# Transformer layer with grouped-query causal attention and top-2 routed LoRA projection

A Trainium2 kernel in Tile, and a series of changes to it. Each change is traced through the code, then its result is given.

The kernel holds all weights in SBUF and walks the sixteen 128-row tiles of `x`, four to a batch. For each tile `qkv` normalizes, projects and rotates, `attention` computes the causal softmax and its product with `v`, `attention_out` applies the output projection, and `ffn` adds the routed LoRA term to the base projection and stores the result. The Tensor engine does the matmuls and transposes into PSUM, the Vector and Scalar engines empty PSUM and do most of the normalizations, the comparisons and the exponentials, and GpSimd does some SBUF-only products, the power in the layer norm and the residual additions. Loads and stores go through `nc.sync`. Tiles come from pools in which a tag has a fixed number of slots, and the semaphores between engines are generated from each tile's writes and reads.

## The reference

~~~python
import numpy as np
import jax
import jax.numpy as jnp
def _softmax(x, axis=-1):
    return jax.nn.softmax(x, axis=axis)
def _gelu(x):
    return jax.nn.gelu(x, approximate=True)
def _silu(x):
    return jax.nn.silu(x)
def _sigmoid(x):
    return jax.nn.sigmoid(x)
def _layernorm(x, axis=-1, eps=1e-05):
    m = jnp.mean(x, axis=axis, keepdims=True)
    v = jnp.var(x, axis=axis, keepdims=True)
    return (x - m) / jnp.sqrt(v + eps)
def _scatter_add(tgt, idx, src, axis=0):
    return tgt.at[idx].add(src)
def _segment_sum(src, seg, n):
    return jax.ops.segment_sum(src, seg, n)
kernel_name = 'mk_sandwich_d1_jaxref_r4_15874d'
def setup_inputs(seed: int=0):
    np.random.seed(seed)
    _w = jnp.asarray
    def _L0_attn_setup():
        import jax, jax.numpy as jnp
        import numpy as np
        import math
        D_MODEL = 1024
        NUM_HEADS = 32
        NUM_KV_HEADS = 8
        HEAD_DIM = D_MODEL // NUM_HEADS
        GROUP = NUM_HEADS // NUM_KV_HEADS
        SEQ_LEN = 512
        BATCH = 2
        ROPE_THETA = 10000.0
        def apply_rope(x, start_pos=0):
            b, h, s, hd = x.shape
            inv_freq = 1.0 / ROPE_THETA ** (jnp.arange(0, hd, 2, dtype=jnp.float32) / hd)
            pos = jnp.arange(start_pos, start_pos + s, dtype=jnp.float32)
            ang = pos[:, None] * inv_freq[None, :]
            cos = jnp.cos(ang).astype(x.dtype)
            sin = jnp.sin(ang).astype(x.dtype)
            xr = x[..., 0::2]
            xi = x[..., 1::2]
            out_r = xr * cos - xi * sin
            out_i = xr * sin + xi * cos
            return jnp.stack([out_r, out_i], axis=-1).reshape(b, h, s, hd)
        key = jax.random.key(seed)
        ks = jax.random.split(key, 5)
        qkv_dim = HEAD_DIM * (NUM_HEADS + 2 * NUM_KV_HEADS)
        scale = 1.0 / math.sqrt(D_MODEL)
        return {'x': jax.random.normal(ks[0], (BATCH, SEQ_LEN, D_MODEL), jnp.float32), 'w_qkv': jax.random.normal(ks[1], (qkv_dim, D_MODEL), jnp.float32) * scale, 'b_qkv': jax.random.normal(ks[2], (qkv_dim,), jnp.float32) * 0.01, 'w_o': jax.random.normal(ks[3], (D_MODEL, D_MODEL), jnp.float32) * scale, 'b_o': jax.random.normal(ks[4], (D_MODEL,), jnp.float32) * 0.01}
    _L0_attn_in = _L0_attn_setup()
    def _L0_ffn_setup():
        import jax, jax.numpy as jnp
        import numpy as np
        B, S, D_IN, D_OUT = (2, 512, 1024, 1024)
        E, K, R = (8, 2, 16)
        SCALING = 32.0 / 16.0
        key = jax.random.key(seed)
        ks = jax.random.split(key, 6)
        x = jax.random.normal(ks[0], (B, S, D_IN), dtype=jnp.float32)
        gate_w = jax.random.normal(ks[1], (E, D_IN), dtype=jnp.float32) * 0.02
        base_w = jax.random.normal(ks[2], (D_OUT, D_IN), dtype=jnp.float32) * 0.02
        base_b = jax.random.normal(ks[3], (D_OUT,), dtype=jnp.float32) * 0.02
        lora_A = jax.random.normal(ks[4], (E, R, D_IN), dtype=jnp.float32) * 0.02
        lora_B = jax.random.normal(ks[5], (E, D_OUT, R), dtype=jnp.float32) * 0.02
        return {'x': x, 'gate_w': gate_w, 'base_w': base_w, 'base_b': base_b, 'lora_A': lora_A, 'lora_B': lora_B}
    _L0_ffn_in = _L0_ffn_setup()
    _d = {'L0_attn_x': _L0_attn_in['x'], 'L0_attn_w_qkv': _L0_attn_in['w_qkv'], 'L0_attn_b_qkv': _L0_attn_in['b_qkv'], 'L0_attn_w_o': _L0_attn_in['w_o'], 'L0_attn_b_o': _L0_attn_in['b_o'], 'L0_ffn_gate_w': _L0_ffn_in['gate_w'], 'L0_ffn_base_w': _L0_ffn_in['base_w'], 'L0_ffn_base_b': _L0_ffn_in['base_b'], 'L0_ffn_lora_A': _L0_ffn_in['lora_A'], 'L0_ffn_lora_B': _L0_ffn_in['lora_B']}
    _x0 = _d['L0_attn_x']
    _d['L0_attn_x'] = jax.random.normal(jax.random.fold_in(jax.random.key(seed), 1), (4, 512, 1024), dtype=_x0.dtype)
    del _x0
    return _d
def reference(L0_attn_x, L0_attn_w_qkv, L0_attn_b_qkv, L0_attn_w_o, L0_attn_b_o, L0_ffn_gate_w, L0_ffn_base_w, L0_ffn_base_b, L0_ffn_lora_A, L0_ffn_lora_B):
    def _L0_attn_ref(x, w_qkv, b_qkv, w_o, b_o):
        import jax, jax.numpy as jnp
        import numpy as np
        import math
        D_MODEL = 1024
        NUM_HEADS = 32
        NUM_KV_HEADS = 8
        HEAD_DIM = D_MODEL // NUM_HEADS
        GROUP = NUM_HEADS // NUM_KV_HEADS
        SEQ_LEN = 512
        BATCH = 2
        ROPE_THETA = 10000.0
        def apply_rope(x, start_pos=0):
            b, h, s, hd = x.shape
            inv_freq = 1.0 / ROPE_THETA ** (jnp.arange(0, hd, 2, dtype=jnp.float32) / hd)
            pos = jnp.arange(start_pos, start_pos + s, dtype=jnp.float32)
            ang = pos[:, None] * inv_freq[None, :]
            cos = jnp.cos(ang).astype(x.dtype)
            sin = jnp.sin(ang).astype(x.dtype)
            xr = x[..., 0::2]
            xi = x[..., 1::2]
            out_r = xr * cos - xi * sin
            out_i = xr * sin + xi * cos
            return jnp.stack([out_r, out_i], axis=-1).reshape(b, h, s, hd)
        bs, seq_len, d_model = x.shape
        qkv = x @ w_qkv.T + b_qkv
        q_dim = NUM_HEADS * HEAD_DIM
        kv_dim = NUM_KV_HEADS * HEAD_DIM
        q, k, v = jnp.split(qkv, [q_dim, q_dim + kv_dim], axis=-1)
        q = q.reshape(bs, seq_len, NUM_HEADS, HEAD_DIM).transpose(0, 2, 1, 3)
        k = k.reshape(bs, seq_len, NUM_KV_HEADS, HEAD_DIM).transpose(0, 2, 1, 3)
        v = v.reshape(bs, seq_len, NUM_KV_HEADS, HEAD_DIM).transpose(0, 2, 1, 3)
        q = apply_rope(q, 0)
        k = apply_rope(k, 0)
        k = jnp.repeat(k, GROUP, axis=1)
        v = jnp.repeat(v, GROUP, axis=1)
        scores = jnp.einsum('bhqd,bhkd->bhqk', q, k) / math.sqrt(HEAD_DIM)
        causal = jnp.tril(jnp.ones((seq_len, seq_len), dtype=bool))
        scores = jnp.where(causal[None, None, :, :], scores, jnp.float32(-1e+20))
        attn = jax.nn.softmax(scores, axis=-1)
        out = jnp.einsum('bhqk,bhkd->bhqd', attn, v)
        out = out.transpose(0, 2, 1, 3).reshape(bs, seq_len, d_model)
        return out @ w_o.T + b_o
    def _L0_ffn_ref(x, gate_w, base_w, base_b, lora_A, lora_B):
        import jax, jax.numpy as jnp
        import numpy as np
        B, S, D_IN, D_OUT = (2, 512, 1024, 1024)
        E, K, R = (8, 2, 16)
        SCALING = 32.0 / 16.0
        gate_logits = jnp.einsum('bsd,ed->bse', x, gate_w)
        weights, selected = jax.lax.top_k(gate_logits, K)
        weights = jax.nn.softmax(weights.astype(jnp.float32), axis=2).astype(x.dtype)
        result = jnp.einsum('bsd,od->bso', x, base_w) + base_b
        w_full = jnp.sum(jax.nn.one_hot(selected, E, dtype=x.dtype) * weights[..., None], axis=2)
        low = jnp.einsum('bsd,erd->ebsr', x, lora_A)
        lora_out = jnp.einsum('ebsr,eor,bse->bso', low, lora_B, w_full)
        result = result + SCALING * lora_out
        return result
    x = L0_attn_x
    x = x + _layernorm(_L0_attn_ref(_layernorm(x, axis=-1), L0_attn_w_qkv, L0_attn_b_qkv, L0_attn_w_o, L0_attn_b_o), axis=-1)
    x = x + _layernorm(_L0_ffn_ref(_layernorm(x, axis=-1), L0_ffn_gate_w, L0_ffn_base_w, L0_ffn_base_b, L0_ffn_lora_A, L0_ffn_lora_B), axis=-1)
    return x
~~~

## The kernel

This version passes the check below.

~~~python
import math
from contextlib import ExitStack
import concourse.bass as bass
import concourse.tile as tile
from concourse import mybir
from concourse.masks import make_causal_mask, make_identity
from concourse._compat import with_exitstack
F32 = mybir.dt.float32
AF = mybir.ActivationFunctionType
ALU = mybir.AluOpType
AX = mybir.AxisListType
P = 128
HEADS, KV_HEADS, HD = 32, 8, 32
GROUP = HEADS // KV_HEADS
E, R = 8, 16
LORA_SCALE = 2.0
EPS = 1e-5
MASKED = -1e30
@with_exitstack
def kernel_body(
    ctx: ExitStack,
    tc: tile.TileContext,
    x: bass.AP,
    w_qkv: bass.AP,
    b_qkv: bass.AP,
    w_o: bass.AP,
    b_o: bass.AP,
    w_gl: bass.AP,
    w_base: bass.AP,
    b_base: bass.AP,
    w_lora: bass.AP,
    rope: bass.AP,
    out: bass.AP,
):
    nc = tc.nc
    NT, D = x.shape
    S = rope.shape[0]
    NQ = S // P
    ND = D // P
    QKV = w_qkv.shape[1]
    KVD = KV_HEADS * HD
    GL = E + E * R
    PSUM = bass.MemoryType.PSUM
    QSCALE = 1.0 / math.sqrt(HD)
    const = ctx.enter_context(tc.tile_pool(name="const", bufs=1))
    xpool = ctx.enter_context(tc.tile_pool(name="xpool", bufs=3))
    wide = ctx.enter_context(tc.tile_pool(name="wide", bufs=2))
    acts = ctx.enter_context(tc.tile_pool(name="acts", bufs=3))
    ropes = ctx.enter_context(tc.tile_pool(name="ropes", bufs=1))
    qpool = ctx.enter_context(tc.tile_pool(name="qpool", bufs=2))
    kvpool = ctx.enter_context(tc.tile_pool(name="kvpool", bufs=1))
    soft = ctx.enter_context(tc.tile_pool(name="soft", bufs=4))
    small = ctx.enter_context(tc.tile_pool(name="small", bufs=4))
    ps_sc = ctx.enter_context(tc.tile_pool(name="ps_sc", bufs=2, space=PSUM))
    ps_t = ctx.enter_context(tc.tile_pool(name="ps_t", bufs=2, space=PSUM))
    ps_acc = ctx.enter_context(tc.tile_pool(name="ps_acc", bufs=2, space=PSUM))
    ident = const.tile([P, P], F32, name="ident")
    make_identity(nc, ident)
    cmask = const.tile([P, P], F32, name="cmask")
    make_causal_mask(nc, cmask, MASKED)
    earlier = const.tile([P, E, E], F32, name="earlier")
    nc.gpsimd.memset(earlier, 1.0)
    nc.gpsimd.affine_select(
        out=earlier,
        in_=earlier,
        compare_op=ALU.is_gt,
        fill=0.0,
        base=0,
        pattern=[[1, E], [-1, E]],
        channel_multiplier=0,
    )
    neg_half = const.tile([P, 1], F32, name="neg_half")
    nc.gpsimd.memset(neg_half, -0.5)
    def load_x(t):
        x_sb = xpool.tile([P, D], F32, tag="x", name=f"x_{t}")
        nc.sync.dma_start(out=x_sb, in_=x[t * P : (t + 1) * P, :])
        return x_sb
    x_next = load_x(0)
    wqkv_sb = const.tile([P, ND, QKV], F32, name="wqkv_sb")
    for c in range(ND):
        nc.sync.dma_start(out=wqkv_sb[:, c, :], in_=w_qkv[c * P : (c + 1) * P, :])
    rope_sb = const.tile([P, NQ, 2, HD], F32, name="rope_sb")
    nc.sync.dma_start(out=rope_sb, in_=rope.rearrange("(i p) a d -> p i a d", p=P))
    bqkv_sb = const.tile([P, QKV], F32, name="bqkv_sb")
    nc.sync.dma_start(out=bqkv_sb, in_=b_qkv.broadcast_to([P, QKV]))
    wo_sb = const.tile([P, ND, D], F32, name="wo_sb")
    for c in range(ND):
        nc.sync.dma_start(out=wo_sb[:, c, :], in_=w_o[c * P : (c + 1) * P, :])
    bo_sb = const.tile([P, D], F32, name="bo_sb")
    nc.sync.dma_start(out=bo_sb, in_=b_o.broadcast_to([P, D]))
    wgl_sb = const.tile([P, ND, GL], F32, name="wgl_sb")
    nc.sync.dma_start(out=wgl_sb, in_=w_gl.rearrange("(c p) e -> p c e", p=P))
    wbase_sb = const.tile([P, ND, D], F32, name="wbase_sb")
    for c in range(ND):
        nc.sync.dma_start(out=wbase_sb[:, c, :], in_=w_base[c * P : (c + 1) * P, :])
    wlora_sb = const.tile([P, D], F32, name="wlora_sb")
    nc.sync.dma_start(out=wlora_sb, in_=w_lora)
    bbase_sb = const.tile([P, D], F32, name="bbase_sb")
    nc.sync.dma_start(out=bbase_sb, in_=b_base.broadcast_to([P, D]))
    def layernorm(dst, src, name):
        stats = small.tile([P, D // 512, 6], F32, tag="stats", name=f"stats_{name}")
        for h in range(D // 512):
            nc.vector.bn_stats(out=stats[:, h, :], in_=src[:, h * 512 : (h + 1) * 512])
        mv = small.tile([P, 2], F32, tag="mv", name=f"mv_{name}")
        nc.vector.bn_aggr(out=mv, in_=stats)
        veps = small.tile([P, 1], F32, tag="veps", name=f"veps_{name}")
        nc.vector.tensor_scalar_add(veps, mv[:, 1:2], EPS)
        rstd = small.tile([P, 1], F32, tag="rstd", name=f"rstd_{name}")
        nc.gpsimd.tensor_tensor(out=rstd, in0=veps, in1=neg_half, op=ALU.pow)
        nc.vector.tensor_scalar(dst, src, mv[:, 0:1], rstd, ALU.subtract, ALU.mult)
    def transposed(src, name):
        dst = acts.tile([P, ND, P], F32, tag="actT", name=f"T_{name}")
        for h in range(ND // 4):
            pt = ps_t.tile([P, 4, P], F32, tag="pt", name=f"pt_{name}_{h}")
            for c in range(4):
                at = (4 * h + c) * P
                nc.tensor.transpose(pt[:, c, :], src[:, at : at + P], ident)
            nc.scalar.copy(dst[:, 4 * h : 4 * h + 4, :], pt)
        return dst
    def project(lhsT, w_sb, at, n, name, last=None):
        acc = ps_acc.tile([P, 512], F32, tag="acc", name=f"acc_{name}")
        for c in range(ND):
            nc.tensor.matmul(
                acc[:, :n],
                lhsT=lhsT[:, c, :],
                rhs=w_sb[:, c, at : at + n],
                start=(c == 0),
                stop=(c == ND - 1 and last is None),
            )
        if last is not None:
            nc.tensor.matmul(
                acc[:, :n], lhsT=last[0], rhs=last[1][:, at : at + n], start=False, stop=True
            )
        return acc
    def rotated(acc, b_at, n, i, name):
        nh = n // HD
        raw = ropes.tile([P, 512], F32, tag="raw", bufs=2, name=f"raw_{name}")
        nc.vector.tensor_add(raw[:, :n], acc[:, :n], bqkv_sb[:, b_at : b_at + n])
        turn = ropes.tile([P, 512], F32, tag="turn", name=f"turn_{name}")
        raw3, turn3 = (a[:, :n].rearrange("p (h d) -> p h d", d=HD) for a in (raw, turn))
        half = HD // 2
        for a, b in ((0, half), (half, 0)):
            sin = rope_sb[:, i, 1, a : a + half].unsqueeze(1).to_broadcast([P, nh, half])
            nc.vector.tensor_tensor(
                out=turn3[:, :, a : a + half], in0=raw3[:, :, b : b + half], in1=sin, op=ALU.mult
            )
        cos = rope_sb[:, i, 0, :].unsqueeze(1).to_broadcast([P, nh, HD])
        nc.gpsimd.tensor_tensor(out=raw3, in0=raw3, in1=cos, op=ALU.mult)
        nc.vector.tensor_add(raw[:, :n], raw[:, :n], turn[:, :n])
        return raw
    def qkv(t, i, x_sb, kT, v):
        xn = wide.tile([P, D], F32, tag="wide", name=f"xn_{t}")
        layernorm(xn, x_sb, f"1_{t}")
        xnT = transposed(xn, f"xn_{t}")
        acc = project(xnT, wqkv_sb, D, 2 * KVD, f"kv_{t}")
        nc.vector.tensor_add(
            v[:, i, :], acc[:, KVD : 2 * KVD], bqkv_sb[:, D + KVD : D + 2 * KVD]
        )
        k = rotated(acc, D, KVD, i, f"k_{t}")
        pt = ps_t.tile([P, 4, P], F32, tag="pt", name=f"pt_k_{t}")
        for c in range(KVD // P):
            nc.tensor.transpose(pt[:, c, :], k[:, c * P : (c + 1) * P], ident)
        nc.scalar.copy(kT[:, :, i * P : (i + 1) * P], pt[:, : KVD // P, :])
        qT = qpool.tile([P, ND, P], F32, tag="qT", name=f"qT_{t}")
        for h in range(D // 512):
            acc = project(xnT, wqkv_sb, h * 512, 512, f"q_{t}_{h}")
            q = rotated(acc, h * 512, 512, i, f"q_{t}_{h}")
            pt = ps_t.tile([P, 4, P], F32, tag="pt", name=f"pt_q_{t}_{h}")
            for c in range(4):
                nc.tensor.transpose(pt[:, c, :], q[:, c * P : (c + 1) * P], ident)
            nc.scalar.activation(qT[:, 4 * h : 4 * h + 4, :], pt, AF.Copy, scale=QSCALE)
        return qT
    def attention(t, i, qT, kT, v):
        n = (i + 1) * P
        aT = acts.tile([P, ND, P], F32, tag="actT", name=f"aT_{t}")
        for c in range(ND):
            kt = c // GROUP
            av = ps_acc.tile([P, 512], F32, tag="acc", name=f"av_{t}_{c}")
            for pair in range(2):
                nm = f"{t}_{c}_{pair}"
                sc = ps_sc.tile([P, 2, 512], F32, tag="sc", name=f"sc_{nm}")
                for a in range(2):
                    rows = slice((2 * pair + a) * HD, (2 * pair + a + 1) * HD)
                    nc.tensor.matmul(
                        sc[:, a, :n],
                        lhsT=qT[rows, c, :],
                        rhs=kT[rows, kt, :n],
                        start=True,
                        stop=True,
                    )
                diag = sc[:, :, i * P : n]
                nc.vector.tensor_tensor(
                    out=diag,
                    in0=diag,
                    in1=cmask.unsqueeze(1).to_broadcast([P, 2, P]),
                    op=ALU.add,
                )
                nmax = small.tile([P, 2], F32, tag="nmax", name=f"nmax_{nm}")
                nc.vector.tensor_reduce(nmax, sc[:, :, :n], AX.X, ALU.max, negate=True)
                pr = [
                    soft.tile([P, 512], F32, tag="pr", name=f"pr_{nm}_{a}") for a in range(2)
                ]
                total = small.tile([P, 2], F32, tag="total", name=f"total_{nm}")
                for a in range(2):
                    nc.scalar.activation(
                        pr[a][:, :n],
                        sc[:, a, :n],
                        AF.Exp,
                        bias=nmax[:, a : a + 1],
                        accum_out=total[:, a : a + 1],
                    )
                rtot = small.tile([P, 2], F32, tag="rtot", name=f"rtot_{nm}")
                nc.vector.reciprocal(rtot, total)
                for a in range(2):
                    r = 2 * pair + a
                    nc.gpsimd.tensor_scalar(
                        pr[a][:, :n], pr[a][:, :n], rtot[:, a : a + 1], 1.0, ALU.mult, ALU.mult
                    )
                    pt = ps_t.tile([P, 4, P], F32, tag="pt", name=f"pt_p_{nm}_{a}")
                    for j in range(i + 1):
                        nc.tensor.transpose(pt[:, j, :], pr[a][:, j * P : (j + 1) * P], ident)
                    prT = soft.tile([P, NQ, P], F32, tag="prT", bufs=3, name=f"prT_{nm}_{a}")
                    if a == 0:
                        nc.vector.tensor_copy(prT[:, : i + 1, :], pt[:, : i + 1, :])
                    else:
                        nc.scalar.copy(prT[:, : i + 1, :], pt[:, : i + 1, :])
                    g = kt * GROUP + r
                    for j in range(i + 1):
                        nc.tensor.matmul(
                            av[r * HD : (r + 1) * HD, :P],
                            lhsT=v[:, j, g * HD : (g + 1) * HD],
                            rhs=prT[:, j, :],
                            start=(j == 0),
                            stop=(j == i),
                        )
            nc.vector.tensor_copy(aT[:, c, :], av[:, :P])
        return aT
    def add_normed(x_sb, y, name):
        layernorm(y, y, name)
        nc.gpsimd.tensor_tensor(out=x_sb, in0=x_sb, in1=y, op=ALU.add)
    def attention_out(t, x_sb, aT):
        o = wide.tile([P, D], F32, tag="wide", name=f"o_{t}")
        for h in range(D // 512):
            cols = slice(h * 512, (h + 1) * 512)
            acc = project(aT, wo_sb, h * 512, 512, f"o_{t}_{h}")
            nc.vector.tensor_add(o[:, cols], acc, bo_sb[:, cols])
        add_normed(x_sb, o, f"2_{t}")
    def gate(t, logits_ps):
        lg = small.tile([P, E], F32, tag="lg", name=f"lg_{t}")
        nc.vector.tensor_copy(lg, logits_ps)
        nmax = small.tile([P, 1], F32, tag="gmax", name=f"gmax_{t}")
        nc.vector.tensor_reduce(nmax, lg, AX.X, ALU.max, negate=True)
        own = lg.unsqueeze(2).to_broadcast([P, E, E])
        other = lg.unsqueeze(1).to_broadcast([P, E, E])
        above = small.tile([P, E, E], F32, tag="above", bufs=1, name=f"above_{t}")
        nc.vector.tensor_tensor(out=above, in0=other, in1=own, op=ALU.is_gt)
        tied = small.tile([P, E, E], F32, tag="tied", bufs=1, name=f"tied_{t}")
        nc.vector.tensor_tensor(out=tied, in0=other, in1=own, op=ALU.is_equal)
        nc.vector.tensor_tensor(out=tied, in0=tied, in1=earlier, op=ALU.mult)
        nc.vector.tensor_tensor(out=above, in0=above, in1=tied, op=ALU.add)
        rank = small.tile([P, E], F32, tag="rank", name=f"rank_{t}")
        nc.vector.tensor_reduce(rank, above, AX.X, ALU.add)
        ex = small.tile([P, E], F32, tag="ex", name=f"ex_{t}")
        nc.scalar.activation(ex, lg, AF.Exp, bias=nmax)
        w = small.tile([P, E], F32, tag="w", name=f"w_{t}")
        total = small.tile([P, 1], F32, tag="gtot", name=f"gtot_{t}")
        nc.vector.scalar_tensor_tensor(
            w, rank, 2.0, ex, ALU.is_lt, ALU.mult, accum_out=total
        )
        nc.vector.reciprocal(total, total)
        nc.vector.tensor_scalar(w, w, total, LORA_SCALE, ALU.mult, ALU.mult)
        return w
    def ffn(t, x_sb):
        h = wide.tile([P, D], F32, tag="wide", name=f"h_{t}")
        layernorm(h, x_sb, f"3_{t}")
        hT = transposed(h, f"h_{t}")
        gl = project(hT, wgl_sb, 0, GL, f"gl_{t}")
        w = gate(t, gl[:, :E])
        low = small.tile([P, E, R], F32, tag="low", bufs=1, name=f"low_{t}")
        nc.vector.tensor_tensor(
            out=low,
            in0=gl[:, E:GL].rearrange("p (e r) -> p e r", r=R),
            in1=w.unsqueeze(2).to_broadcast([P, E, R]),
            op=ALU.mult,
        )
        pt = ps_t.tile([P, 4, P], F32, tag="pt", name=f"pt_low_{t}")
        nc.tensor.transpose(pt[:, 0, :], low.rearrange("p e r -> p (e r)"), ident)
        lowT = small.tile([P, P], F32, tag="lowT", bufs=1, name=f"lowT_{t}")
        nc.scalar.copy(lowT, pt[:, 0, :])
        f = wide.tile([P, D], F32, tag="wide", name=f"f_{t}")
        for n in range(D // 512):
            cols = slice(n * 512, (n + 1) * 512)
            acc = project(hT, wbase_sb, n * 512, 512, f"f_{t}_{n}", last=(lowT, wlora_sb))
            nc.vector.tensor_add(f[:, cols], acc, bbase_sb[:, cols])
        add_normed(x_sb, f, f"4_{t}")
        nc.sync.dma_start(out=out[t * P : (t + 1) * P, :], in_=x_sb)
    kT = v = None
    for t in range(NT // P):
        i = t % NQ
        if i == 0:
            kT = kvpool.tile([P, KVD // P, S], F32, tag="kT", name=f"kT_{t}")
            v = kvpool.tile([P, NQ, KVD], F32, tag="v", name=f"v_{t}")
        x_sb = x_next
        qT = qkv(t, i, x_sb, kT, v)
        if t + 1 < NT // P:
            x_next = load_x(t + 1)
        aT = attention(t, i, qT, kT, v)
        attention_out(t, x_sb, aT)
        ffn(t, x_sb)
def _arrays(inputs):
    import numpy as np
    a = {k: np.asarray(v) for k, v in inputs.items()}
    x = a["L0_attn_x"]
    b, s, d = x.shape
    half = HD // 2
    paired = np.concatenate([np.arange(half) * 2, np.arange(half) * 2 + 1])
    per = P // HD
    heads = np.array(
        [
            (kt * per + r) * GROUP + j
            for kt in range(KV_HEADS // per)
            for j in range(GROUP)
            for r in range(per)
        ]
    )
    q_cols = (heads[:, None] * HD + paired[None, :]).ravel()
    k_cols = d + (np.arange(KV_HEADS)[:, None] * HD + paired[None, :]).ravel()
    v_cols = d + KV_HEADS * HD + np.arange(KV_HEADS * HD)
    order = np.concatenate([q_cols, k_cols, v_cols])
    o_rows = (heads[:, None] * HD + np.arange(HD)[None, :]).ravel()
    one = np.float32(1.0)
    freq = one / np.float32(10000.0) ** (np.arange(0, HD, 2, dtype=np.float32) / np.float32(HD))
    angle = np.arange(s, dtype=np.float32)[:, None] * freq[None, :].astype(np.float32)
    cos, sin = np.cos(angle), np.sin(angle)
    rope = np.stack(
        [np.concatenate([cos, cos], 1), np.concatenate([-sin, sin], 1)], axis=1
    ).astype(np.float32)
    e, r, _ = a["L0_ffn_lora_A"].shape
    lora_a = a["L0_ffn_lora_A"].reshape(e * r, d)
    laid = {
        "x": x.reshape(b * s, d),
        "w_qkv": a["L0_attn_w_qkv"].T[:, order],
        "b_qkv": a["L0_attn_b_qkv"][order][None, :],
        "w_o": a["L0_attn_w_o"].T[o_rows, :],
        "b_o": a["L0_attn_b_o"][None, :],
        "w_gl": np.concatenate([a["L0_ffn_gate_w"], lora_a], axis=0).T,
        "w_base": a["L0_ffn_base_w"].T,
        "b_base": a["L0_ffn_base_b"][None, :],
        "w_lora": a["L0_ffn_lora_B"].transpose(0, 2, 1).reshape(e * r, d),
        "rope": rope,
    }
    return {k: np.ascontiguousarray(v) for k, v in laid.items()}, (b, s, d)
def kernel(**inputs):
    import concourse.bacc as _bacc
    import concourse.tile as _tile
    from concourse.bass_utils import run_bass_kernel_spmd as _run
    laid, shape = _arrays(inputs)
    nc = _bacc.Bacc("TRN2", target_bir_lowering=False, num_devices=1)
    arrays, args = {}, []
    for name, a in laid.items():
        arrays[f"in_{name}_dram"] = a
        args.append(
            nc.dram_tensor(
                f"in_{name}_dram", a.shape, mybir.dt.from_np(a.dtype), kind="ExternalInput"
            ).ap()
        )
    args.append(
        nc.dram_tensor(
            "out_0_dram", (shape[0] * shape[1], shape[2]), F32, kind="ExternalOutput"
        ).ap()
    )
    with _tile.TileContext(nc) as tc:
        kernel_body(tc, *args)
    r = _run(nc, [arrays], core_ids=[0])
    return r.results[0]["out_0_dram"].reshape(shape)
~~~

## The check

Each version is built for the chip and then run in the instruction-level simulator with its race detector on. The run must end, and the outputs must be finite and agree with the reference within bounds. A version can fail by a data race (a PSUM bank conflict among them), a semaphore race, a deadlock, NaN or inf, wrong values, a read of memory that it has not written, or a refusal by the build. The simulator fills memory that was never written with NaN and refuses most reads of bytes that still belong to an earlier tile. Tile gives a tile its slot at its first write; tiles of one tag take their slots in the order in which the code first writes them, while other ready work may be reordered; a deadlock over slots is found when the kernel is built.

## Change 1, to the kernel above

~~~diff
--- before.py
+++ after.py
@@ -170,10 +170,9 @@
                 nc.tensor.transpose(pt[:, c, :], q[:, c * P : (c + 1) * P], ident)
             nc.scalar.activation(qT[:, 4 * h : 4 * h + 4, :], pt, AF.Copy, scale=QSCALE)
         return qT
-    def attention(t, i, qT, kT, v):
+    def attention(t, i, qT, kT, v, aT, tiles):
         n = (i + 1) * P
-        aT = acts.tile([P, ND, P], F32, tag="actT", name=f"aT_{t}")
-        for c in range(ND):
+        for c in tiles:
             kt = c // GROUP
             av = ps_acc.tile([P, 512], F32, tag="acc", name=f"av_{t}_{c}")
             for pair in range(2):
@@ -294,19 +293,30 @@
             nc.vector.tensor_add(f[:, cols], acc, bbase_sb[:, cols])
         add_normed(x_sb, f, f"4_{t}")
         nc.sync.dma_start(out=out[t * P : (t + 1) * P, :], in_=x_sb)
-    kT = v = None
+    def begin(t):
+        nonlocal x_next
+        x_sb = x_next
+        if t + 1 < NT // P:
+            x_next = load_x(t + 1)
+        return x_sb, qkv(t, t % NQ, x_sb, kT, v)
+    before = None
     for t in range(NT // P):
         i = t % NQ
         if i == 0:
             kT = kvpool.tile([P, KVD // P, S], F32, tag="kT", name=f"kT_{t}")
             v = kvpool.tile([P, NQ, KVD], F32, tag="v", name=f"v_{t}")
-        x_sb = x_next
-        qT = qkv(t, i, x_sb, kT, v)
-        if t + 1 < NT // P:
-            x_next = load_x(t + 1)
-        aT = attention(t, i, qT, kT, v)
+            x_sb, qT = begin(t)
+        aT = acts.tile([P, ND, P], F32, tag="actT", name=f"aT_{t}")
+        if before is not None:
+            ffn(*before)
+        attention(t, i, qT, kT, v, aT, range(ND // 2))
+        after = begin(t + 1) if i + 1 < NQ else None
+        attention(t, i, qT, kT, v, aT, range(ND // 2, ND))
         attention_out(t, x_sb, aT)
-        ffn(t, x_sb)
+        before = (t, x_sb)
+        if after is not None:
+            x_sb, qT = after
+    ffn(*before)
 def _arrays(inputs):
     import numpy as np
     a = {k: np.asarray(v) for k, v in inputs.items()}
~~~

The change splits `attention` into two halves of `c`, runs the next tile's `qkv` between them through `begin` where that tile is in the same batch, and defers each `ffn` past the end of its iteration. Two things are to be checked: whether the `actT`, `x`, `wide` and `qT` slots can be freed in the new first-write order without a cycle, and whether `begin` gives each tile its own `x_sb`, `qT`, `kT` and `v`.

First writes of `actT` run `T_xn_0`, `aT_0`, `T_xn_1`, `T_h_0`, `aT_1`, `T_xn_2`, `T_h_1`. Of three slots, `T_h_0` takes that of `T_xn_0`, last read in `begin(0)`; `aT_1` and `T_xn_2` take between them those of `T_xn_1`, last read in `begin(1)`, and of `aT_0`, last read in `attention_out`. From there each first write likewise finds the slot of a tile whose last read comes earlier in the code, also at `t` = 4, where `T_xn_4` comes before `T_h_3`.

`begin(t)` loads `x` of `t + 1` into the slot of `t - 2`, whose store ends an `ffn` that the loop calls earlier. `qT` of `t + 2` waits for the second half of `attention(t)`. A `wide` tile is consumed by `transposed` or `add_normed` before the next but one is written. Every wait points backwards, so no circle closes.

`begin` takes `x_next` before reloading it, and `after` holds its pair until `before = (t, x_sb)` has kept the old tile. `kT` and `v` are rebound at `i == 0` ahead of `begin(t)`, and their single slots are freed by `attention(t - 1)`, which comes earlier. The early call needs `i + 1 < NQ`, so it fills block `i + 1` of the same batch, beyond what `attention(t)` reads.

Verdict: it passes the check.

Result: the version passed the check.

## Change 2, to the kernel above

~~~diff
--- before.py
+++ after.py
@@ -252,9 +252,9 @@
         nc.vector.tensor_reduce(nmax, lg, AX.X, ALU.max, negate=True)
         own = lg.unsqueeze(2).to_broadcast([P, E, E])
         other = lg.unsqueeze(1).to_broadcast([P, E, E])
-        above = small.tile([P, E, E], F32, tag="above", bufs=1, name=f"above_{t}")
+        above = small.tile([P, E, E], F32, tag="above", name=f"above_{t}")
         nc.vector.tensor_tensor(out=above, in0=other, in1=own, op=ALU.is_gt)
-        tied = small.tile([P, E, E], F32, tag="tied", bufs=1, name=f"tied_{t}")
+        tied = small.tile([P, E, E], F32, tag="tied", name=f"tied_{t}")
         nc.vector.tensor_tensor(out=tied, in0=other, in1=own, op=ALU.is_equal)
         nc.vector.tensor_tensor(out=tied, in0=tied, in1=earlier, op=ALU.mult)
         nc.vector.tensor_tensor(out=above, in0=above, in1=tied, op=ALU.add)
~~~

The change drops `bufs=1` from `above` and `tied` in `gate`, so both tags take the four buffers of `small`. Two things are to be checked: whether the enlarged `small` pool fits in each SBUF partition beside the other pools, and whether the comparisons, the product with `earlier` and the `rank` reduction of one `gate` call all use that call's `above` and `tied`.

Per partition `const` holds `wqkv_sb` at 48 KiB, `wo_sb` and `wbase_sb` at 32 KiB each and 24.53 KiB of other tiles, 136.53 KiB in all. Then come `xpool` 12, `wide` 8, `acts` 12, `ropes` 6, `qpool` 8, `kvpool` 8 and `soft` 14, which makes 204.53 KiB. The Trainium skill's page on SBUF gives 224 KiB less 16 KiB of descriptor scratch, so 3.47 KiB at most remain for `small`.

Slots are rounded to 32 bytes. `stats` takes 4 × 64 bytes, twelve tags of at most 32 bytes take 4 × 32 each, and `low` and `lowT` take 512 each: 2,816 bytes. `above` and `tied` are 8 × 8 × 4 = 256 bytes, and four of each are 2,048. The pool comes to 4,864 bytes, or 4.75 KiB, which is more than remains.

In `gate` the `is_gt` and `is_equal` results, the product with `earlier`, the sum and the `rank` reduction all go through handles bound in the same call, so the second place holds. The pool `small` cannot be placed.

Verdict: the build refuses it.

Result: the version was refused by the build.

~~~text
ValueError: Not enough space for pool "small" with 4.75 kb per partition, max_allocated=0 in MemoryType.SB. There was 3.3125 kb per partition left
  Pool allocated at kernel.py:53
  line 373, in kernel: kernel_body(tc, *args)
~~~

## Change 3, to the kernel above

~~~diff
--- before.py
+++ after.py
@@ -276,7 +276,7 @@
         hT = transposed(h, f"h_{t}")
         gl = project(hT, wgl_sb, 0, GL, f"gl_{t}")
         w = gate(t, gl[:, :E])
-        low = small.tile([P, E, R], F32, tag="low", bufs=1, name=f"low_{t}")
+        low = small.tile([P, E, R], F32, tag="low", bufs=2, name=f"low_{t}")
         nc.vector.tensor_tensor(
             out=low,
             in0=gl[:, E:GL].rearrange("p (e r) -> p e r", r=R),
@@ -285,7 +285,7 @@
         )
         pt = ps_t.tile([P, 4, P], F32, tag="pt", name=f"pt_low_{t}")
         nc.tensor.transpose(pt[:, 0, :], low.rearrange("p e r -> p (e r)"), ident)
-        lowT = small.tile([P, P], F32, tag="lowT", bufs=1, name=f"lowT_{t}")
+        lowT = small.tile([P, P], F32, tag="lowT", bufs=2, name=f"lowT_{t}")
         nc.scalar.copy(lowT, pt[:, 0, :])
         f = wide.tile([P, D], F32, tag="wide", name=f"f_{t}")
         for n in range(D // 512):
~~~

The change gives `low` and `lowT` in `ffn` two buffers each in place of one. Two things are to be checked: whether the transpose and the last matmul of each `project` call on `wbase_sb` read the `low` and `lowT` written for the same `t`, and whether the added buffers fit in each SBUF partition with everything else allocated.

`ffn` binds `low` and `lowT` as local names. One `nc.vector.tensor_tensor` writes all 8 × 16 columns of `low`, the transpose reads them into `pt[:, 0, :]`, and `nc.scalar.copy` writes the whole of `lowT`. Both `project` calls on `wbase_sb` receive that handle through `last=(lowT, wlora_sb)`. A second slot changes which bytes a later `t` uses, never which handle is read, so the first place holds.

For the second, each slot of `low` is 128 × 4 = 512 bytes and so is each of `lowT`; two of each are 2,048 bytes. `above` and `tied` add 512, `stats` 4 × 64 = 256, and the twelve tags rounded up to 32 bytes add 12 × 4 × 32 = 1,536. `small` needs 4,352 bytes, or 4.25 KiB.

Ahead of it stand `const` 136.53, `xpool` 12, `wide` 8, `acts` 12, `ropes` 6, `qpool` 8, `kvpool` 8 and `soft` 14, together 204.53 KiB. By the Trainium skill's page on SBUF about 208 KiB are usable, which leaves 3.47. The pool is 0.78 KiB too large and has no place.

Verdict: the build refuses it.

Result: the version was refused by the build.

~~~text
ValueError: Not enough space for pool "small" with 4.25 kb per partition, max_allocated=0 in MemoryType.SB. There was 3.3125 kb per partition left
  Pool allocated at kernel.py:53
  line 373, in kernel: kernel_body(tc, *args)
~~~

## Change 4, to the kernel above

~~~diff
--- before.py
+++ after.py
@@ -49,7 +49,7 @@
     ropes = ctx.enter_context(tc.tile_pool(name="ropes", bufs=1))
     qpool = ctx.enter_context(tc.tile_pool(name="qpool", bufs=2))
     kvpool = ctx.enter_context(tc.tile_pool(name="kvpool", bufs=1))
-    soft = ctx.enter_context(tc.tile_pool(name="soft", bufs=4))
+    soft = ctx.enter_context(tc.tile_pool(name="soft", bufs=2))
     small = ctx.enter_context(tc.tile_pool(name="small", bufs=4))
     ps_sc = ctx.enter_context(tc.tile_pool(name="ps_sc", bufs=2, space=PSUM))
     ps_t = ctx.enter_context(tc.tile_pool(name="ps_t", bufs=2, space=PSUM))
@@ -136,17 +136,20 @@
         nh = n // HD
         raw = ropes.tile([P, 512], F32, tag="raw", bufs=2, name=f"raw_{name}")
         nc.vector.tensor_add(raw[:, :n], acc[:, :n], bqkv_sb[:, b_at : b_at + n])
-        turn = ropes.tile([P, 512], F32, tag="turn", name=f"turn_{name}")
-        raw3, turn3 = (a[:, :n].rearrange("p (h d) -> p h d", d=HD) for a in (raw, turn))
+        t1 = ropes.tile([P, 512], F32, tag="t1", name=f"t1_{name}")
+        t2 = ropes.tile([P, 512], F32, tag="t2", name=f"t2_{name}")
+        raw3, t13, t23 = (
+            a[:, :n].rearrange("p (h d) -> p h d", d=HD) for a in (raw, t1, t2)
+        )
         half = HD // 2
+        cos = rope_sb[:, i, 0, :].unsqueeze(1).to_broadcast([P, nh, HD])
+        nc.gpsimd.tensor_tensor(out=t13, in0=raw3, in1=cos, op=ALU.mult)
         for a, b in ((0, half), (half, 0)):
             sin = rope_sb[:, i, 1, a : a + half].unsqueeze(1).to_broadcast([P, nh, half])
             nc.vector.tensor_tensor(
-                out=turn3[:, :, a : a + half], in0=raw3[:, :, b : b + half], in1=sin, op=ALU.mult
+                out=t23[:, :, a : a + half], in0=raw3[:, :, b : b + half], in1=sin, op=ALU.mult
             )
-        cos = rope_sb[:, i, 0, :].unsqueeze(1).to_broadcast([P, nh, HD])
-        nc.gpsimd.tensor_tensor(out=raw3, in0=raw3, in1=cos, op=ALU.mult)
-        nc.vector.tensor_add(raw[:, :n], raw[:, :n], turn[:, :n])
+        nc.vector.tensor_add(raw[:, :n], t1[:, :n], t2[:, :n])
         return raw
     def qkv(t, i, x_sb, kT, v):
         xn = wide.tile([P, D], F32, tag="wide", name=f"xn_{t}")
@@ -197,13 +200,11 @@
                 )
                 nmax = small.tile([P, 2], F32, tag="nmax", name=f"nmax_{nm}")
                 nc.vector.tensor_reduce(nmax, sc[:, :, :n], AX.X, ALU.max, negate=True)
-                pr = [
-                    soft.tile([P, 512], F32, tag="pr", name=f"pr_{nm}_{a}") for a in range(2)
-                ]
+                pr = soft.tile([P, 2, 512], F32, tag="pr", name=f"pr_{nm}")
                 total = small.tile([P, 2], F32, tag="total", name=f"total_{nm}")
                 for a in range(2):
                     nc.scalar.activation(
-                        pr[a][:, :n],
+                        pr[:, a, :n],
                         sc[:, a, :n],
                         AF.Exp,
                         bias=nmax[:, a : a + 1],
@@ -211,25 +212,25 @@
                     )
                 rtot = small.tile([P, 2], F32, tag="rtot", name=f"rtot_{nm}")
                 nc.vector.reciprocal(rtot, total)
+                prT = soft.tile([P, 2, NQ, P], F32, tag="prT", name=f"prT_{nm}")
                 for a in range(2):
                     r = 2 * pair + a
                     nc.gpsimd.tensor_scalar(
-                        pr[a][:, :n], pr[a][:, :n], rtot[:, a : a + 1], 1.0, ALU.mult, ALU.mult
+                        pr[:, a, :n], pr[:, a, :n], rtot[:, a : a + 1], 1.0, ALU.mult, ALU.mult
                     )
                     pt = ps_t.tile([P, 4, P], F32, tag="pt", name=f"pt_p_{nm}_{a}")
                     for j in range(i + 1):
-                        nc.tensor.transpose(pt[:, j, :], pr[a][:, j * P : (j + 1) * P], ident)
-                    prT = soft.tile([P, NQ, P], F32, tag="prT", bufs=3, name=f"prT_{nm}_{a}")
+                        nc.tensor.transpose(pt[:, j, :], pr[:, a, j * P : (j + 1) * P], ident)
                     if a == 0:
-                        nc.vector.tensor_copy(prT[:, : i + 1, :], pt[:, : i + 1, :])
+                        nc.vector.tensor_copy(prT[:, a, : i + 1, :], pt[:, : i + 1, :])
                     else:
-                        nc.scalar.copy(prT[:, : i + 1, :], pt[:, : i + 1, :])
+                        nc.scalar.copy(prT[:, a, : i + 1, :], pt[:, : i + 1, :])
                     g = kt * GROUP + r
                     for j in range(i + 1):
                         nc.tensor.matmul(
                             av[r * HD : (r + 1) * HD, :P],
                             lhsT=v[:, j, g * HD : (g + 1) * HD],
-                            rhs=prT[:, j, :],
+                            rhs=prT[:, a, j, :],
                             start=(j == 0),
                             stop=(j == i),
                         )
@@ -252,9 +253,9 @@
         nc.vector.tensor_reduce(nmax, lg, AX.X, ALU.max, negate=True)
         own = lg.unsqueeze(2).to_broadcast([P, E, E])
         other = lg.unsqueeze(1).to_broadcast([P, E, E])
-        above = small.tile([P, E, E], F32, tag="above", bufs=1, name=f"above_{t}")
+        above = small.tile([P, E, E], F32, tag="above", name=f"above_{t}")
         nc.vector.tensor_tensor(out=above, in0=other, in1=own, op=ALU.is_gt)
-        tied = small.tile([P, E, E], F32, tag="tied", bufs=1, name=f"tied_{t}")
+        tied = small.tile([P, E, E], F32, tag="tied", name=f"tied_{t}")
         nc.vector.tensor_tensor(out=tied, in0=other, in1=own, op=ALU.is_equal)
         nc.vector.tensor_tensor(out=tied, in0=tied, in1=earlier, op=ALU.mult)
         nc.vector.tensor_tensor(out=above, in0=above, in1=tied, op=ALU.add)
@@ -276,7 +277,7 @@
         hT = transposed(h, f"h_{t}")
         gl = project(hT, wgl_sb, 0, GL, f"gl_{t}")
         w = gate(t, gl[:, :E])
-        low = small.tile([P, E, R], F32, tag="low", bufs=1, name=f"low_{t}")
+        low = small.tile([P, E, R], F32, tag="low", bufs=2, name=f"low_{t}")
         nc.vector.tensor_tensor(
             out=low,
             in0=gl[:, E:GL].rearrange("p (e r) -> p e r", r=R),
@@ -285,7 +286,7 @@
         )
         pt = ps_t.tile([P, 4, P], F32, tag="pt", name=f"pt_low_{t}")
         nc.tensor.transpose(pt[:, 0, :], low.rearrange("p e r -> p (e r)"), ident)
-        lowT = small.tile([P, P], F32, tag="lowT", bufs=1, name=f"lowT_{t}")
+        lowT = small.tile([P, P], F32, tag="lowT", bufs=2, name=f"lowT_{t}")
         nc.scalar.copy(lowT, pt[:, 0, :])
         f = wide.tile([P, D], F32, tag="wide", name=f"f_{t}")
         for n in range(D // 512):
~~~

The change merges `pr` and `prT` into two-row tiles with two buffers, splits the rotary product into `t1` and `t2`, and adds buffers for `above`, `tied`, `low` and `lowT`. Two things are to be checked: whether the resized pools together fit in each SBUF partition, and whether row `a` of `pr` and `prT` is written before its transposes and matmuls read it.

The pools opened before `soft` are `const` 136.53 KiB, `xpool` 12, `wide` 8, `acts` 12, `ropes`, `qpool` 8 and `kvpool` 8. `ropes` now has `raw` at 2 × 2 KiB and `t1` and `t2` at 2 KiB each, so 8 KiB where `raw` and `turn` took 6. The sum is 192.53 KiB. The Trainium skill's page on SBUF leaves about 208 KiB usable, hence 15.47 for `soft`.

`pr` is 2 × 512 × 4 = 4 KiB in two slots, and `prT` is 2 × 4 × 128 × 4 = 4 KiB in two slots. That is 16 KiB, over the 15.47 left. `small` is a second fault: with the added buffers it needs 5.75 KiB more. It is opened one line after `soft`, so the overflow of `soft` is met first.

Row `a` of `pr` is written by its `Exp`, scaled in place on GpSimd and then transposed. Row `a` of `prT` gets blocks `: i + 1` from its copy before the matmuls read `prT[:, a, j, :]` with `j` up to `i`. The second place holds, but the layout fails.

Verdict: the build refuses it.

Result: the version was refused by the build.

~~~text
ValueError: Not enough space for pool "soft" with 16 kb per partition, max_allocated=0 in MemoryType.SB. There was 15.3125 kb per partition left
  Pool allocated at kernel.py:52
  line 374, in kernel: kernel_body(tc, *args)
~~~

## Change 5, to the kernel above

~~~diff
--- before.py
+++ after.py
@@ -49,7 +49,7 @@
     ropes = ctx.enter_context(tc.tile_pool(name="ropes", bufs=1))
     qpool = ctx.enter_context(tc.tile_pool(name="qpool", bufs=2))
     kvpool = ctx.enter_context(tc.tile_pool(name="kvpool", bufs=1))
-    soft = ctx.enter_context(tc.tile_pool(name="soft", bufs=4))
+    soft = ctx.enter_context(tc.tile_pool(name="soft", bufs=2))
     small = ctx.enter_context(tc.tile_pool(name="small", bufs=4))
     ps_sc = ctx.enter_context(tc.tile_pool(name="ps_sc", bufs=2, space=PSUM))
     ps_t = ctx.enter_context(tc.tile_pool(name="ps_t", bufs=2, space=PSUM))
@@ -252,9 +252,9 @@
         nc.vector.tensor_reduce(nmax, lg, AX.X, ALU.max, negate=True)
         own = lg.unsqueeze(2).to_broadcast([P, E, E])
         other = lg.unsqueeze(1).to_broadcast([P, E, E])
-        above = small.tile([P, E, E], F32, tag="above", bufs=1, name=f"above_{t}")
+        above = small.tile([P, E, E], F32, tag="above", name=f"above_{t}")
         nc.vector.tensor_tensor(out=above, in0=other, in1=own, op=ALU.is_gt)
-        tied = small.tile([P, E, E], F32, tag="tied", bufs=1, name=f"tied_{t}")
+        tied = small.tile([P, E, E], F32, tag="tied", name=f"tied_{t}")
         nc.vector.tensor_tensor(out=tied, in0=other, in1=own, op=ALU.is_equal)
         nc.vector.tensor_tensor(out=tied, in0=tied, in1=earlier, op=ALU.mult)
         nc.vector.tensor_tensor(out=above, in0=above, in1=tied, op=ALU.add)
~~~

The change lowers the default of `soft` from four buffers to two and drops `bufs=1` from `above` and `tied`, which then take the four of `small`. Two things are to be checked: whether both `pr` tiles of a pair can be held and released with two slots without a cycle, and whether the resulting `soft` and `small` fit in SBUF beside the other pools.

Tag `pr` now has two slots, and a pair's two `Exp` activations take both at their first writes. What frees slot `a` is the last transpose of `pr[a]`. That transpose needs `rtot`, computed from the `total` that the same two activations wrote, and the scaling on GpSimd. It also needs a `pt` slot, freed by an earlier copy out of PSUM; `prT` keeps its own `bufs=3` and is freed by earlier `av` matmuls. The next pair's first `Exp` therefore waits only on instructions that the code writes before it, and nothing in that chain waits for this `Exp`. No circle exists.

`soft` falls to 2 × 2 KiB for `pr` plus 3 × 2 KiB for `prT`, 10 KiB. With `const` 136.53, `xpool` 12, `wide` 8, `acts` 12, `ropes` 6, `qpool` 8 and `kvpool` 8, the sum ahead of `small` is 200.53 KiB.

`small` holds 2,816 bytes in its unchanged tags and 2 × 4 × 256 = 2,048 in `above` and `tied`, which is 4.75 KiB. The total of 205.28 KiB stays under the 208 usable.

Verdict: it passes the check.

Result: the version passed the check.
